# A change to a kernel

A Trainium2 kernel in raw Bass. Each change is traced through the code before it is run; then its result is given, and at the end why.

## The inputs

From the reference program:

~~~python
kernel_name = 'mk_flamingo_gated_d1_seqx_r8_b4b61e'
~~~

The reference program's inputs, by name, type and shape:

~~~text
x: float32 [16, 128, 128]
ctx_2048: float32 [16, 128, 256]
mask_BxS2_fk1: float32 [16, 128]
g_xattn: float32 [1]
g_ffn: float32 [1]
L0_xattn_W_src: float32 [256, 256]
L0_xattn_b_src: float32 [256]
L0_xattn_W_tgt: float32 [128, 128]
L0_xattn_b_tgt: float32 [128]
L0_xattn_W_out: float32 [128, 256]
L0_xattn_b_out: float32 [128]
L0_ffn_w1: float32 [8, 352, 128]
L0_ffn_w2: float32 [8, 128, 352]
L0_ffn_w3: float32 [8, 352, 128]
L0_ffn_new_w1: float32 [1, 352, 128]
L0_ffn_new_w2: float32 [1, 128, 352]
L0_ffn_new_w3: float32 [1, 352, 128]
L0_ffn_gate_weight: float32 [8, 128]
L0_ffn_new_gate_weight: float32 [1, 128]
L0_ffn_gate_bias: float32 [1]
~~~

## The kernel

This version passes the check below. Parts that the changes do not touch are left out, as marked.

~~~python
from contextlib import ExitStack
import concourse.bass as bass
from concourse import mybir
ALU = mybir.AluOpType
ACT = mybir.ActivationFunctionType
AX = mybir.AxisListType
F32 = mybir.dt.float32
BF16 = mybir.dt.bfloat16
I32 = mybir.dt.int32
F32R = mybir.dt.float32r
P = 128
NB = 16
D = 128
FC = 2
H, HD = 8, 16
HP = 32
UN = 4
NG = NB // UN
GT = UN * P
NE, HID = 9, 352
# ... lines 21 to 23 left out
HH, RH = H // 2, P // 2
NT = 2 * NB + NE - 1
TR, YR = 8, 16
PARTS = [slice(0, 4), slice(4, 8), slice(8, 12), slice(12, 14), slice(14, 16)]
RW = D + 2
SUMMED = 2
BY_DVE, BY_POOL, BY_PE, ALL_PE = (0, 1), 2, 3, 4
C_ID, C_WEIGHT = D, D + 1
CAP = NB * P + P
EARLY = (TR, TR)
TILES = EARLY + (NT - sum(EARLY),)
PACK, SHIFT = TR // 2, NE
# ... lines 36 to 39 left out
TOP_EPS = 1e-20
# ... lines 41 to 53 stand in the diff
        def ps(name, shape):
            return ctx.enter_context(nc.psum_tensor(name, shape, F32))
        def sem(name):
            return ctx.enter_context(nc.semaphore(name))
        fst, cst = sb("fst", [P, sum(FIRST.values())]), sb("cst", [P, sum(CONSTS.values())])
        row_cst, part = sb("row_cst", [1, sum(ROW_CONSTS.values())]), {}
        for whole, widths in ((fst, FIRST), (cst, CONSTS), (row_cst, ROW_CONSTS)):
            at = 0
            for name, width in widths.items():
                part[name] = whole[:, at:at + width]
                at += width
        ident, head_rows = part["ident"], part["head_rows"]
# ... lines 66 to 78 stand in the diff
        qT = sb("qT", [P, (NB + 1) * P])
        vals, factors = sb("vals", [P, NB, H, HD + 1]), sb("factors", [P, NB, HD + 1])
        v_cur = sb("v_cur", [P, UN, H, HP])
# ... lines 82 to 90 stand in the diff
        key = sb("key", [P, UN, NE])
# ... lines 92 to 94 left out
        both = sb("both", [P, UN, NE], BF16)
# ... lines 96 to 99 left out
        stage = sb("stage", [P, 2, 2, UN, RW])
# ... lines 101 to 107 left out
        pads = sb("pads", [P, NE, RW])
# ... lines 109 to 114 stand in the diff
        kheads = sb("kheads", [P, HH, NB * P])
        ys = kheads[:].rearrange("p h t -> p (h t)")[:, 0:2 * NB * D].rearrange("p (b c d) -> p b c d", b=NB, c=2)
        chosen_rows = kheads[:].rearrange("p h t -> p (h t)")[:, 2 * NB * D:(2 + SUMMED) * NB * P].rearrange("p (s b t) -> p s b t", s=SUMMED, b=NB)
# ... lines 118 to 125 stand in the diff
        ps_a, ps_b = ps("ps_a", [P, GT]), ps("ps_b", [P, GT])
# ... lines 127 to 134 stand in the diff
        ld_w2, st_pad = sem("ld_w2"), sem("st_pad")
        ld_w13 = [sem(f"ld_w13_{n}") for n in range(NE // 3)]
        st_rows = [sem(f"st_rows{n}") for n in range(UN)]
        ld_tile = [sem(f"ld_tile{n}") for n in range(TR)]
# ... lines 139 to 141 left out
        x2_stored, x2_back, st_out = sem("x2_stored"), sem("x2_back"), sem("st_out")
        dve_chain, act_chain, pool_set, table_chain = sem("dve_chain"), sem("act_chain"), sem("pool_set"), sem("table_chain")
        scaled_w = sem("scaled_w")
# ... lines 145 to 147 left out
        v_mm, k_mm, q_mm, r_mm = sem("v_mm"), sem("k_mm"), sem("q_mm"), sem("r_mm")
        v_done, k_done, q_done, r_done = sem("v_done"), sem("k_done"), sem("q_done"), sem("r_done")
        kh_pool, kh_dve, kh_act, res_done, bias_set = sem("kh_pool"), sem("kh_dve"), sem("kh_act"), sem("res_done"), sem("bias_set")
        v_set, scores, lessened, prob = (sem(n) for n in ("v_set", "scores", "lessened", "prob"))
        pt_a, pt_b, pt_copied, pv, o_copied = sem("pt_a"), sem("pt_b"), sem("pt_copied"), sem("pv"), sem("o_copied")
# ... lines 153 to 160 stand in the diff
            "pad_set", "chosen", "ranked", "ranks_kept", "weighed", "label_set", "rows_known", "table_set"))
        x_turned, x_high, x_low, h1_mm, h3_mm, silu_done, hid_done = (sem(n) for n in (
            "x_turned", "x_high", "x_low", "h1_mm", "h3_mm", "silu_done", "hid_done"))
        hid_turned, hid_copied, y_mm, y_done, y_added = (sem(n) for n in ("hid_turned", "hid_copied", "y_mm", "y_done", "y_added"))
# ... lines 165 to 169 left out
        def routed(k, r, at):
            group, rest = divmod(k - at, UN)
            return group if r == at % UN and 0 <= group < NG else None
        def on(k, lag):
            return 0 <= k - lag < NB
# ... lines 175 to 187 left out
        def in_switch(k):
            return k == SWITCH
# ... lines 190 to 192 left out
        def _(sp):
            def load_x(n):
                sp.dma_start(xs[:, n * UN:(n + 1) * UN, :], x[:, n * UN:(n + 1) * UN, :]).then_inc(ld_x[n], 16)
            def load_ctx(j):
                cols = slice(j * GT, (j + 1) * GT)
                sp.dma_start(ctx_r[:, j % NCTX, :, :], ctxT[:, :, cols]).then_inc(ld_ctx[j], 16)
            def load_mask(j):
                cols = slice(j * GT, (j + 1) * GT)
                sp.dma_start(mask_b[:, cols], mask[cols].partition_broadcast(P)).then_inc(ld_msk[j], 16)
            def load_w13(n):
                sp.dma_start(w13_low[:, 3 * n:3 * n + 3].bitcast(F32), w13T[3 * n:3 * n + 3].rearrange("e p a b -> p e a b")).then_inc(ld_w13[n], 16)
            sp.dma_start(w_src[:], w_srcT).then_inc(ld_src, 16)
            load_ctx(0)
            sp.dma_start(w_tgt[:], w_tgtT).then_inc(ld_tgt, 16)
# ... lines 207 to 216 stand in the diff
            load_ctx(3)
# ... lines 218 to 226 left out
            sp.dma_start(w2[:], w2T.rearrange("e p a b -> p e a b")).then_inc(ld_w2, 16)
            sp.dma_start(y_rows.rearrange("(p n) d -> p n d", p=P), pads[:, 0:1, 0:D].to_broadcast([P, 2 * NB, D])).then_inc(st_zero, 16)
            out_tok = out.rearrange("b t d -> (b t) d").rearrange("(p n) d -> p n d", p=P)
            AHEAD = 4
# ... lines 231 to 237 stand in the diff
                    sp.wait_ge(st_rows[p], (NG - len(EARLY) + n) * 32)
# ... lines 239 to 247 left out
            for t in range(sum(EARLY), NT):
                sp.wait_ge(ids_cast, t + 1 - TR)
                sp.wait_ge(y_done, t + 1 - TR)
# ... lines 251 to 257 stand in the diff
            y_tok = y_rows.rearrange("(p n c) d -> p n c d", p=P, c=2)
            sp.wait_ge(x2_back, 16)
            for g, here in enumerate(PARTS):
                sp.dma_start(ys[:, here, :, :], y_tok[:, here, :, :]).then_inc(ld_y[g], 16)
# ... lines 262 to 269 left out
        def _(act):
# ... lines 271 to 275 left out
            def norm(j):
# ... lines 277 to 279 left out
                for b in range(UN):
                    at = j * UN + b
                    last = nc.scalar.activation(xn1[:, j % 2, b, :], xs[:, at, :], ACT.Identity, scale=rs1[:, at:at + 1], bias=off1[:, at:at + 1])
                last.then_inc(ln1, 1)
            def high(e):
                act.wait_ge(ld_w13[e // 3], 16)
                nc.scalar.copy(w13_high[:, e], w13_low[:, e].bitcast(F32)).then_inc(w_high, 1)
            norm(0)
            def scale_out():
# ... lines 289 to 295 stand in the diff
            act.wait_ge(ld_first, 16)
            for j in range(NG):
                act.wait_ge(xn1_turned, j + 1)
                act.wait_ge(r_mm, j + 1)
# ... lines 300 to 305 left out
                for h in range(KH_DVE, HH):
                    last = nc.scalar.activation(kheads[:, h, j * GT:(j + 1) * GT], kT[:, j % 2, :], ACT.Copy,
                                                scale=head_rows[:, h:h + 1])
# ... lines 309 to 314 stand in the diff
                act.wait_ge(lessened, 2 * k + half + 1)
# ... lines 316 to 321 left out
            def step(k, r, i):
                if on(k, 1):
# ... lines 324 to 326 left out
                    act.wait_ge(pt_a, b + 1)
# ... lines 328 to 334 stand in the diff
                if on(k, 1):
# ... lines 336 to 346 left out
            def sigmoid_exps(g):
# ... lines 348 to 350 left out
                nc.scalar.activation(sigs[:], logits[:], ACT.Exp, scale=-1.0).then_inc(sig_exp, 1)
            def turned_back(k):
# ... lines 353 to 360 stand in the diff
            def tile(k, r, i):
                if has(k, 0) and not in_switch(k):
# ... lines 363 to 365 left out
                    nc.scalar.copy(xg_high[:, r % 2, :], bank[6][:, 0:P]).then_inc(x_high, 1)
                if has(k, 1):
                    t, q = k - 1, (r - 1) % 2
                    act.wait_ge(h1_mm, t + 1)
# ... lines 370 to 377 stand in the diff
                    act.wait_ge(y_mm, t + 1)
                    if t >= YR:
                        act.wait_ge(st_y[t % YR], t // YR * 16)
                    nc.scalar.activation(yt[:, t % YR, :], bank[1 if is_last(t) else 5][:, 0:D], ACT.Copy, scale=xg[:, place, C_WEIGHT:C_WEIGHT + 1]).then_inc(y_done, 1)
# ... lines 382 to 394 left out
            nc.scalar.copy(chosen_rows[:, 0, PARTS[BY_POOL], :], sum_of(BY_POOL)).then_inc(last_out, 1)
            act.wait_ge(summed, ALL_PE + 1)
            nc.scalar.copy(xs[:, PARTS[ALL_PE], :], sum_of(ALL_PE)).then_inc(last_out, 1)
# ... lines 398 to 403 stand in the diff
            nc.gpsimd.memset(zero[:], 0)
# ... lines 405 to 409 left out
            def rstd(j):
                here = slice(j * UN, (j + 1) * UN)
# ... lines 412 to 422 left out
            for j in range(NG):
                pool.wait_ge(k_done, j + 2)
                for h in range(KH_POOL):
                    last = nc.gpsimd.tensor_tensor(kheads[:, h, j * GT:(j + 1) * GT], kT[:, j % 2, :],
                                                   head_rows[:, h:h + 1].to_broadcast([P, GT]), ALU.mult)
                last.then_inc(kh_pool, 1)
# ... lines 429 to 441 stand in the diff
                    if routed(k, r, 2 * UN + 1 + p) is not None:
                        scatter(routed(k, r, 2 * UN + 1 + p), p, (0,))
                if on(k, 3):
                    keep(k - 3)
# ... lines 446 to 451 stand in the diff
                nc.gpsimd.tensor_copy(stage[:, par, 1, place, 0:D], stage[:, par, 0, place, 0:D]).then_inc(kept, 1)
            def rstd2_of(b):
                q = b % 2
# ... lines 455 to 461 stand in the diff
                    pool.wait_ge(spaced, spaces[0])
# ... lines 463 to 518 left out
        def _(dve):
            links = [0]
            def link(ins):
                links[0] += 1
                ins.then_inc(dve_chain, 1)
                dve.wait_ge(dve_chain, links[0])
# ... lines 525 to 552 left out
            def low(e):
                dve.wait_ge(w_high, e + 1)
                nc.vector.tensor_tensor(w13_low[:, e], w13_low[:, e].bitcast(F32), w13_high[:, e].bitcast(F32), ALU.subtract).then_inc(w_low, 1)
            def spread(j):
                dve.wait_ge(k_done, j + 2)
# ... lines 558 to 563 stand in the diff
                nc.vector.tensor_tensor(vals[:, here, :, 0:HD], bank[0].rearrange("p (b h d) -> p b h d", b=UN, h=H),
                                        b_val[:].rearrange("p (h d) -> p h d", h=H).unsqueeze(1).to_broadcast([P, UN, H, HD]), ALU.add).then_inc(v_done, 1)
# ... lines 566 to 568 left out
                dve.wait_ge(k_mm, j + 1)
# ... lines 570 to 577 stand in the diff
                if j + 2 < NG:
                    stats(j + 2)
# ... lines 580 to 586 stand in the diff
                    low(j - 2)
# ... lines 588 to 605 left out
            def above_knee(g):
                knee = sigs[:, GZ:GZ + 1]
                route_link(g, "keys", nc.vector.tensor_scalar(over[:], sigs[:, 0:GZ], knee, knee, ALU.max, ALU.subtract))
                flat_key = key[:].rearrange("p b e -> p (b e)")
                route_link(g, "keys", nc.vector.scalar_tensor_tensor(flat_key, over[:], STRETCH, flat_key, ALU.mult, ALU.add))
                assert route_links["keys"] == LINKS["keys"]
# ... lines 612 to 614 left out
            def find_top(g):
                route_links.clear()
                for b in range(UN):
                    last = nc.vector.max(top[:, b, :], key[:, b, :])
                route_link(g, "choose", last)
                for b in range(UN):
                    last = nc.vector.max_index(top_at[:, b, :], top[:, b, :], key[:, b, :])
                route_link(g, "choose", last)
            def mark_top(g):
                last = nc.vector.tensor_tensor(choices[:], part["experts"].unsqueeze(1).unsqueeze(1).to_broadcast([P, 2, UN, NE]),
                                               top_at[:, :, 0:2].rearrange("p b c -> p c b").unsqueeze(3).to_broadcast([P, 2, UN, NE]), ALU.is_equal)
                route_link(g, "choose", last)
                assert route_links["choose"] == LINKS["choose"]
                if g >= 1:
                    dve.wait_ge(ranked, g)
                nc.vector.tensor_tensor(both[:], choices[:, 0, :, :], choices[:, 1, :, :], ALU.add).then_inc(chosen, 1)
# ... lines 631 to 636 left out
            def weigh(g):
                route_links.clear()
                dve.wait_ge(chosen, g + 1)
                route_link(g, "weigh", nc.vector.tensor_tensor(flat_of, flat_choices, of_choices(sigs[:, 0:GZ]), ALU.mult))
                route_link(g, "weigh", nc.vector.tensor_reduce(sel_sig[:], chosen_of[:], AX.X, ALU.add))
                route_link(g, "weigh", nc.vector.scalar_tensor_tensor(total[:], sel_sig[:, 0, :], TOP_EPS, sel_sig[:, 1, :], ALU.add, ALU.add))
                route_link(g, "weigh", nc.vector.reciprocal(total[:], total[:]))
                for p in range(UN):
                    if g >= 2:
                        dve.wait_ge(st_rows[p], (g - 1) * 32)
                nc.vector.scalar_tensor_tensor(stage[:, g % 2, :, :, C_WEIGHT], sel_sig[:], tgates[:, 1:2], total[:].unsqueeze(1).to_broadcast([P, 2, UN]),
                                               ALU.mult, ALU.mult).then_inc(weighed, 1)
                nc.vector.tensor_scalar(stage[:, g % 2, :, :, C_ID], part["first_ids"].rearrange("p (c b) -> p c b", c=2), 2.0 * UN * P * g, None, ALU.add)
                assert route_links["weigh"] == LINKS["weigh"]
# ... lines 651 to 654 left out
                route_link(g, "place", nc.vector.tensor_tensor(flat_slots, flat_choices, of_choices(ranked_row), ALU.mult))
                route_link(g, "place", nc.vector.tensor_reduce(slot_f[:], slots_of[:], AX.X, ALU.add))
# ... lines 657 to 663 left out
            def unturn(b, q):
# ... lines 665 to 670 left out
                nc.vector.tensor_tensor(upd[:, q, :].rearrange("p (h d) -> p h d", h=H), turned[:, :, 0:HD],
                                        rden[:, q, :].unsqueeze(2).to_broadcast([P, H, HD]), ALU.mult).then_inc(normed, 1)
            def norm2(b):
                q, par, place = b % 2, b // UN % 2, b % UN
# ... lines 675 to 686 stand in the diff
                                        placed[:, (g + 1) % 2, UN:UN + 1, :].to_broadcast([P, UN + 1, NE]), ALU.add).then_inc(ranks_kept, 1)
            def second(b):
# ... lines 689 to 698 stand in the diff
                nc.vector.bn_aggr(mv2[:, q, :], st2[:, q, :]).then_inc(var2, 1)
# ... lines 700 to 742 left out
            def count_tiles(n):
                if n == 0:
                    dve.wait_ge(ld_row, 16)
                spare = (P - 1) / 2 if n == len(EARLY) else -(P - 1) / 2
                rows = placed[0:1, (n + 1) % 2, UN, :]
                table_link(nc.vector.tensor_scalar(in_tiles[:], rows, spare, 1.0 / P, ALU.add, ALU.mult))
                table_link(nc.vector.scalar_tensor_tensor(tile_count[:], in_tiles[:], ROUNDER, part["first_tiles"][0:1], ALU.add, ALU.subtract))
                table_link(nc.vector.tensor_tensor(tiles_of[:], tile_count[:], used[:, 0:NE], ALU.subtract))
# ... lines 751 to 770 left out
            def table_used(n):
                tiles, first, by_expert = table_span(n)
                table_link(nc.vector.tensor_scalar(reach[:, 1:NE + 1], end[:], float(tiles), None, ALU.min))
                if n:
                    table_link(nc.vector.tensor_tensor(step_of[:], reach[:, 1:NE + 1], reach[:, 0:NE], ALU.subtract))
                    table_link(nc.vector.tensor_tensor(used[:, 0:NE], used[:, 0:NE], step_of[:], ALU.add))
                else:
                    table_link(nc.vector.tensor_tensor(used[:, 0:NE], reach[:, 1:NE + 1], reach[:, 0:NE], ALU.subtract))
# ... lines 779 to 793 left out
            def choose_rows(u, n):
                here = slice(u * UN, (u + 1) * UN)
                nc.vector.tensor_tensor(chosen_rows[:, n, here], part["rows_of"].unsqueeze(1).to_broadcast([P, UN, P]),
                                        apart[:, n, here].unsqueeze(2).to_broadcast([P, UN, P]), ALU.is_equal).then_inc(row_chosen, 1)
            def cast_ids(t, place, turn):
# ... lines 799 to 801 left out
                nc.vector.tensor_copy(ids_in[:, t % YR:t % YR + 1], xg[:, place, C_ID:C_ID + 1]).then_inc(ids_cast, 1)
            def high_in_switch(k, r):
# ... lines 804 to 830 stand in the diff
                    high_in_switch(k, r)
# ... lines 832 to 857 left out
            def between(k):
# ... lines 859 to 861 left out
                    norm2(NB - 1)
# ... lines 863 to 877 stand in the diff
                choose_rows(u, 1)
            dve.wait_ge(x2_back, 16)
            for u in BY_DVE:
                here = PARTS[u]
# ... lines 882 to 898 left out
        def _(pe):
# ... lines 900 to 925 left out
            def queries_and_rest(j):
                r = j % 2
                if j == 0:
# ... lines 929 to 942 stand in the diff
            for j in range(1, NG):
# ... lines 944 to 958 left out
            def step(k, r, i):
                if k == 0:
# ... lines 961 to 966 stand in the diff
                    pe.wait_ge(kh_act, NG + 2)
# ... lines 968 to 978 left out
                if on(k, 1):
                    b, q = k - 1, (r - 1) % 2
                    for half, done in enumerate((pt_a, pt_b)):
                        pe.wait_ge(prob, 2 * b + half + 1)
                        if after(b, 1):
                            pe.wait_ge(pt_copied, b * 2 - 1 + half)
# ... lines 985 to 991 stand in the diff
                    pe.wait_ge(v_set, b + 1)
                    if after(b, 1):
                        pe.wait_ge(o_copied, b)
                    for h in range(H):
                        pe.wait_ge(pt_copied, b * 2 + 1 + h // UN) if h % UN == 0 else None
                        row = HP * (h % UN)
# ... lines 998 to 1005 stand in the diff
                nc.tensor.matmul(ps_b[:, at:at + GZ], rows_below[:], sel, start=True, stop=False, skip_group_check=True)
                for n in range(1, UN):
                    nc.tensor.matmul(ps_b[:, at + n * NE:at + GZ], ones[:], sel[:, 0:(UN - n) * NE], start=False, stop=(n == UN - 1), skip_group_check=True)
                for b in range(UN):
                    last = nc.tensor.matmul(ps_b[:, at + GZ:at + GZ + NE], ones[:], both[:, b, :], start=(b == 0), stop=(b == UN - 1), skip_group_check=True)
                last.then_inc(ranked, 1)
            def keep_busy(free_bank, times):
                for n in range(times):
                    nc.tensor.matmul(bank[free_bank], ones[:], ones[:].unsqueeze(1).to_broadcast([P, UN, P]), start=True, stop=True)
            def turn_out(b):
# ... lines 1016 to 1018 left out
                if b >= 1:
                    pe.wait_ge(x2_done, (b - 1) * 2 + 1)
                for a in range(2):
# ... lines 1022 to 1055 stand in the diff
            turn_rows(NB + 1)
# ... lines 1057 to 1075 left out
            def tile(k, r, i):
                if has(k, 0):
                    pe.wait_ge(ld_tile[r], i * 16 + 16)
# ... lines 1079 to 1086 stand in the diff
                    pe.wait_ge(x_low, t + 1)
# ... lines 1088 to 1091 left out
                if has(k, 0):
                    if r % PACK == PACK - 1:
                        if r == TR - 1 and i < len(EARLY):
# ... lines 1095 to 1102 stand in the diff
                    into = bank[5]
# ... lines 1104 to 1122 left out
                if is_last(k - 1):
                    pe.wait_ge(hid_done, NT)
                    for c, c0 in enumerate(CH):
                        last = nc.tensor.transpose(bank[0][:, c * P:(c + 1) * P], hid[:, (NT - 1) % 2, c0:c0 + P], ident)
# ... lines 1127 to 1134 stand in the diff
            pe.wait_ge(hid_done, NT)
            pe.wait_ge(x2_back, 16)
            for u in (BY_PE, ALL_PE):
                flat = xs[:, PARTS[u], :].rearrange("p b d -> p (b d)")
                nc.tensor.matmul(sum_bank(u)[:, 0:flat.shape[1]], ident, flat, start=True, stop=False)
            for u, part_of in enumerate(PARTS):
                for n in range(SUMMED):
                    pe.wait_ge(row_chosen, n * UN + part_of.start // UN + 1)
                for b in range(part_of.start, part_of.stop):
                    here = sum_bank(u)[:, (b - part_of.start) * D:(b - part_of.start + 1) * D]
# ... lines 1145 to 1156 left out
def kernel(x, ctx_2048, mask_BxS2_fk1, g_xattn, g_ffn, L0_xattn_W_src, L0_xattn_b_src, L0_xattn_W_tgt, L0_xattn_b_tgt,
# ... lines 1158 to 1170 left out
    parts = {
# ... lines 1172 to 1181 left out
        "blocks": np.arange(NB),
        "gates": np.concatenate([g_xattn, g_ffn]),
# ... lines 1184 to 1189 stand in the diff
        "digits": np.tile(float(SHIFT) ** np.arange(PACK), NT // PACK),
        "rows_below": np.arange(P)[:, None] < np.arange(P)[None, :],
    }
    first, consts = (np.concatenate([np.broadcast_to(parts[n], (P, w)) for n, w in widths.items()], axis=1).astype(np.float32)
                     for widths in (FIRST, CONSTS))
    row_consts = np.concatenate([parts[n] for n in ROW_CONSTS]).astype(np.float32).reshape(1, -1)
    arrays = {
# ... lines 1197 to 1202 left out
        "w_srcT": split(np.asarray(L0_xattn_W_src).T),
        "w_tgtT": np.asarray(L0_xattn_W_tgt).T,
# ... lines 1205 to 1211 stand in the diff
    args = [nc.dram_tensor(k, v.shape, mybir.dt.from_np(v.dtype), kind="ExternalInput").ap() for k, v in arrays.items()]
    out = nc.dram_tensor("out_0", (NB, P, D), F32, kind="ExternalOutput").ap()
    x_rows = nc.dram_tensor("x_rows", (NE * CAP + P, RW), F32).ap()
    y_rows = nc.dram_tensor("y_rows", (2 * NB * P, D), F32).ap()
# ... lines 1216 to 1218 left out
~~~

## The check

Each version is built for the chip and then run in the instruction-level simulator with its race detector on. The run must end, and the outputs must be finite and agree with the reference within bounds. A version can fail by a data race, a semaphore race, a deadlock, NaN or inf, wrong values, a read of memory that it has not written, or a refusal by the build. The simulator fills memory that was never written with NaN and refuses most reads of bytes that still belong to an earlier tile.

## Change 1, to the kernel above

~~~diff
--- before.py
+++ after.py
@@ -41,13 +41,15 @@
 KNEE = 8.0
 FLOOR = -88.72
 STRETCH = 1024.0
-SWITCH = 3
-FIRST = {"ident": P, "head_rows": HH, "gates": 2, "b_key": 1, "b_qry": 1, "b_val": D}
+SWITCH = 2
+DE = D + NE
+WIDE = DE + NE
+FIRST = {"ident": P, "head_rows": HH, "gates": 2, "b_key": 1, "b_qry": 1, "b_val": D, "gate_w": NE, "b_out": 1}
 CONSTS = {"mask_t": NB, "b_res": D, "rows_below": P, "experts": NE, "first_rows": NE, "first_ids": 2 * UN, "nowhere": 1, "gate_b": NE, "rows_of": P, "blocks": NB}
 ROW_CONSTS = {"first_tiles": NE, "experts_upto": NE * NE, "tiles": NT, "digits": NT}
 ROUNDER = 1.5 * 2.0 ** 23
 NCTX, WARM = 3, 24
-def build(nc, x, ctxT, mask, first, consts, row_consts, w_srcT, w_tgtT, w_outT, w13T, w2T, gateT, x_rows, y_rows, out):
+def build(nc, x, ctxT, mask, first, consts, row_consts, w_srcT, w_tgtT, w_outT, w13T, w2T, w_outN, x_rows, y_rows, out):
     with ExitStack() as ctx:
         def sb(name, shape, dt=F32):
             return ctx.enter_context(nc.sbuf_tensor(name, shape, dt))
@@ -66,13 +68,15 @@
         gates, tgates = part["gates"], sb("tgates", [P, 2])
         w_src = sb("w_src", [P, FC, 2 * D])
         w_tgt = sb("w_tgt", [P, D])
-        w_out, w_outg = sb("w_out", [P, 2, D]), sb("w_outg", [P, 2, D])
+        w_out, w_outg = sb("w_out", [P, 2, D]), sb("w_outg", [P, 2, WIDE])
+        b_gate, c_gate = sb("b_gate", [P, NE]), sb("c_gate", [P, NE])
         b_key, b_qry, b_val = part["b_key"], part["b_qry"], part["b_val"]
         b_res, b_resg, mask_t = part["b_res"], sb("b_resg", [P, D]), part["mask_t"]
         bias_b = sb("bias_b", [P, NB * P], BF16)
         share = sb("share", [P, P], BF16)
         minus_half, minus_one, spare = sb("minus_half", [P, UN]), sb("minus_one", [P, UN]), sb("spare", [P, 3 * D], BF16)
-        xs = sb("xs", [P, NB, D])
+        xs, xz = sb("xs", [P, NB, D]), sb("xz", [P, NB, DE])
+        ext_raw, sd1 = sb("ext_raw", [P, NB, 2 * NE]), sb("sd1", [P, NB])
         st1, mv1 = sb("st1", [P, NB, 6]), sb("mv1", [P, NB, 2])
         ve1, rs1 = sb("ve1", [P, NB]), sb("rs1", [P, NB])
         less1, off1 = sb("less1", [P, NB]), sb("off1", [P, NB])
@@ -82,9 +86,9 @@
         less, probs = sb("less", [P, 2, H]), sb("probs", [P, 2, H, P])
         probsT = sb("probsT", [P, 2, H, P])
         oT = sb("oT", [P, 2, 2, P])
-        rden, upd, ulT = sb("rden", [P, 2, H]), sb("upd", [P, 2, D]), sb("ulT", [P, 2, 2, P])
-        st2, mv2, ve2, rs2 = sb("st2", [P, 2, 6]), sb("mv2", [P, 2, 2]), sb("ve2", [P, 2]), sb("rs2", [P, 2])
-        gate_w, gate_bb = sb("gate_w", [P, NE]), part["gate_b"]
+        rden, upd, ulT = sb("rden", [P, 2, H]), sb("upd", [P, 2, D]), sb("ulT", [P, 2, P])
+        st2, mv2, ve2, rs2 = sb("st2", [P, 2, 6]), sb("mv2", [P, 2, 2]), sb("ve2", [P, 2]), sb("rs2", [P, NB])
+        gate_bb = part["gate_b"]
         GZ = UN * NE
         z, logits, sigs = sb("z", [P, GZ]), sb("logits", [P, GZ + 1]), sb("sigs", [P, GZ + 1])
         over = sb("over", [P, GZ])
@@ -109,6 +113,10 @@
         ids_in = sb("ids_in", [P, YR], I32)
         xg, xg_high, xg_low, ids, zero = sb("xg", [P, TR, RW]), sb("xg_high", [P, 2, P], F32R), sb("xg_low", [P, 2, P], F32R), sb("ids", [P, YR], I32), sb("zero", [P, 1], I32)
         flat = [t[:].rearrange("p a h t -> p (a h t)") for t in (probs, probsT)]
+        w_nat, mean_w = flat[0][:, 0:2 * D], flat[0][:, 2 * D:2 * D + P]
+        xn1 = flat[1][:, 0:2 * GT].rearrange("p (r b d) -> p r b d", r=2, b=UN)
+        xn1T = flat[1][:, 2 * GT:4 * GT].rearrange("p (r t) -> p r t", r=2)
+        ext_x, ext_sum = (stage[:].rearrange("p a c b w -> p (a c b w)")[:, i * NB * NE:(i + 1) * NB * NE].rearrange("p (b e) -> p b e", b=NB) for i in range(2))
         gated, hid = (flat[0][:, i * 2 * HID:(i + 1) * 2 * HID].rearrange("p (r h) -> p r h", r=2) for i in range(2))
         hidT = flat[1][:, 0:2 * NC * P].rearrange("p (r c t) -> p r c t", r=2, c=NC)
         yt = vals[:].rearrange("p b h d -> p (b h d)")[:, 0:YR * D].rearrange("p (r d) -> p r d", r=YR)
@@ -118,8 +126,8 @@
         token, apart = sb("token", [P, SUMMED]), sb("apart", [P, SUMMED, NB])
         w13_high, w13_low = sb("w13_high", [P, NE, 2, HID], F32R), sb("w13_low", [P, NE, 2, HID], F32R)
         with ExitStack() as projections:
-            mask_b, ctx_r, xn1, xn1T, kT = (projections.enter_context(nc.sbuf_tensor(n, shape, F32)) for n, shape in (
-                ("mask_b", [P, NB * P]), ("ctx_r", [P, NCTX, FC, GT]), ("xn1", [P, 2, UN, D]), ("xn1T", [P, 2, GT]), ("kT", [P, 2, GT])))
+            mask_b, ctx_r, kT = (projections.enter_context(nc.sbuf_tensor(n, shape, F32)) for n, shape in (
+                ("mask_b", [P, NB * P]), ("ctx_r", [P, NCTX, FC, GT]), ("kT", [P, 2, GT])))
         w2 = sb("w2", [P, NE, NC, D])
         score_ps = ps("score_ps", [P, 2, H, P])
         pt_ps = ps("pt_ps", [P, 2, UN, P])
@@ -127,8 +135,10 @@
         bank = [score_ps[:, i // 2, UN * (i % 2):UN * (i % 2) + UN, :] for i in range(4)]
         bank += [pt_ps[:, 0, :, :], pt_ps[:, 1, :, :]]
         bank = [b.rearrange("p a t -> p (a t)") for b in bank] + [ps_a[:, :], ps_b[:, :]]
-        ld_src, ld_first, ld_rest, ld_tgt, ld_out, ld_gate, ld_row = (sem(n) for n in (
-            "ld_src", "ld_first", "ld_rest", "ld_tgt", "ld_out", "ld_gate", "ld_row"))
+        rest = score_ps[:, 1].rearrange("p h t -> p (h t)").rearrange("p (a c) -> p a c", a=2)[:, :, 0:2 * WIDE].rearrange("p a (b w) -> p a b w", b=2)
+        ext_ps = bank[4][:, 0:4 * NE]
+        ld_src, ld_first, ld_rest, ld_tgt, ld_out, ld_nat, ld_row = (sem(n) for n in (
+            "ld_src", "ld_first", "ld_rest", "ld_tgt", "ld_out", "ld_nat", "ld_row"))
         ones_set = sem("ones_set")
         ld_x = [sem(f"ld_x{n}") for n in range(NG)]
         ld_ctx, ld_msk = [sem(f"ld_ctx{n}") for n in range(NG)], [sem(f"ld_msk{n}") for n in range(NG)]
@@ -153,8 +163,10 @@
         o_turned, rdened, normed, ul_turned, ul_copied = (sem(n) for n in ("o_turned", "rdened", "normed", "ul_turned", "ul_copied"))
         o_mm, x2_done, eps_added, var2, rstd2, ln2 = (sem(n) for n in (
             "o_mm", "x2_done", "eps_added", "var2", "rstd2", "ln2"))
-        lg_mm, lg_kept, lg_ready, sig_exp, route_chain = (sem(n) for n in (
-            "lg_mm", "lg_kept", "lg_ready", "sig_exp", "route_chain"))
+        lg_scaled, lg_kept, lg_ready, sig_exp, route_chain = (sem(n) for n in (
+            "lg_scaled", "lg_kept", "lg_ready", "sig_exp", "route_chain"))
+        mean_set, mean_mm, centred, ext_mm, ext_kept, ext_chain, ext_done = (sem(n) for n in (
+            "mean_set", "mean_mm", "centred", "ext_mm", "ext_kept", "ext_chain", "ext_done"))
         spaced = sem("spaced")
         ids_cast, ids_copied, kept, w_high, w_low = sem("ids_cast"), sem("ids_copied"), sem("kept"), sem("w_high"), sem("w_low")
         pad_set, chosen, ranked, ranks_kept, weighed, label_set, rows_known, table_set = (sem(n) for n in (
@@ -207,10 +219,10 @@
             load_mask(0)
             load_ctx(1)
             load_mask(1)
+            sp.dma_start(w_nat[:], w_outN).then_inc(ld_nat, 16)
             load_x(2)
             load_ctx(2)
             load_mask(2)
-            sp.dma_start(gate_w[:], gateT).then_inc(ld_gate, 16)
             load_w13(0)
             load_x(3)
             sp.wait_ge(r_mm, 2 + NG - NCTX)
@@ -231,7 +243,7 @@
             for n in range(len(EARLY)):
                 if n == 1:
                     sp.wait_ge(x2_done, NB * 2 - 1)
-                    sp.dma_start(out.rearrange("b t d -> t b d"), xs[:]).then_inc(x2_stored, 16)
+                    sp.dma_start(out.rearrange("b t d -> t b d"), xz[:, :, 0:D]).then_inc(x2_stored, 16)
                 sp.wait_ge(rows_known, n + 1)
                 rows = [sp.value_load(row_of[0:1, n * TR + r:n * TR + r + 1], min_val=0, max_val=NE * CAP) for r in range(AHEAD)]
                 for p in range(UN):
@@ -251,7 +263,6 @@
                 row = sp.value_load(row_of[0:1, t:t + 1], min_val=0, max_val=NE * CAP)
                 sp.dma_start(xg[:, t % TR, :], x_rows[bass.ds(row, P), :]).then_inc(ld_tile[t % TR], 16)
             sp.wait_ge(x2_stored, 16)
-            sp.wait_ge(ln2, NB)
             sp.dma_start(xs[:], out_tok).then_inc(x2_back, 16)
             for place in range(YR):
                 sp.wait_ge(st_y[place], len(range(place, NT - SUMMED, YR)) * 16)
@@ -289,7 +300,10 @@
                 act.wait_ge(ld_out, 16)
                 nc.scalar.activation(tgates[:], gates[:], ACT.Tanh).then_inc(act_chain, 1)
                 act.wait_ge(act_chain, 1)
-                nc.scalar.activation(w_outg[:], w_out[:], ACT.Copy, scale=tgates[:, 0:1]).then_inc(scaled_w, 1)
+                nc.scalar.activation(w_outg[:, :, 0:D], w_out[:], ACT.Copy, scale=tgates[:, 0:1])
+                act.wait_ge(ext_mm, 1)
+                nc.scalar.activation(c_gate[:], ext_ps[:, 3 * NE:4 * NE], ACT.Copy, scale=tgates[:, 0:1])
+                nc.scalar.activation(w_outg[:, :, D:DE], ext_ps[:, NE:3 * NE].rearrange("p (a e) -> p a e", a=2), ACT.Copy, scale=tgates[:, 0:1]).then_inc(scaled_w, 1)
             def scale_bias():
                 act.wait_ge(ld_rest, 16)
                 nc.scalar.activation(b_resg[:], b_res[:], ACT.Copy, scale=tgates[:, 0:1]).then_inc(scaled_w, 1)
@@ -309,6 +323,8 @@
                 last.then_inc(kh_act, 1)
                 if j == 0:
                     scale_bias()
+                act.wait_ge(r_mm, j + 3)
+                nc.scalar.copy(ext_raw[:, j * UN:(j + 1) * UN, :].rearrange("p (a b) e -> p a b e", a=2), rest[:, :, :, D:WIDE]).then_inc(ext_kept, 1)
                 for e in ((), (0, 1), (2, 3), (4, 5, 6))[j]:
                     high(e)
             def exps(k, r, half):
@@ -328,7 +344,7 @@
                     nc.scalar.copy(probsT[:, q, 0:UN, :], pt_ps[:, 0, :, :]).then_inc(pt_copied, 1)
                     act.wait_ge(pt_b, b + 1)
                     nc.scalar.copy(probsT[:, q, UN:H, :], pt_ps[:, 1, :, :]).then_inc(pt_copied, 1)
-                if on(k, 2) or on(k, 3):
+                if on(k, 2):
                     turned_back(k)
                 if on(k, 0):
                     exps(k, r, 0)
@@ -353,8 +369,7 @@
                 act.wait_ge(ul_turned, k - 1)
                 if k >= 4:
                     act.wait_ge(o_mm, min(k - 3, NB))
-                low, high = 0 if on(k, 2) else 1, 2 if on(k, 3) else 1
-                nc.scalar.copy(ulT[:, k % 2, low:high, :], ps_b[:, low * P:high * P].rearrange("p (a t) -> p a t", a=high - low)).then_inc(ul_copied, 1)
+                nc.scalar.copy(ulT[:, k % 2, :], ps_b[:, 0:P]).then_inc(ul_copied, 1)
             turns(step)
             nc.scalar.preload_act_table(ACT.Silu)
             turned_back(NB + 1)
@@ -370,8 +385,6 @@
                     if t >= 2:
                         act.wait_ge(hid_done, t - 1)
                     nc.scalar.activation(gated[:, q, :], bank[q][:, 0:HID], ACT.Silu).then_inc(silu_done, 1)
-                if k == SWITCH - 1:
-                    turned_back(NB + 2)
                 if has(k, 3) and not in_switch(k):
                     t, place = k - 3, (r - 3) % TR
                     turn = i if r >= 3 else i - 1
@@ -398,6 +411,7 @@
         @block.gpsimd
         def _(pool):
             nc.gpsimd.memset(ones[:], 1.0).then_inc(ones_set, 1)
+            nc.gpsimd.memset(mean_w[:], 1.0 / P).then_inc(mean_set, 1)
             nc.gpsimd.memset(minus_half[:], -0.5)
             nc.gpsimd.memset(minus_one[:], -1.0)
             nc.gpsimd.memset(share[:], 1.0 / RH)
@@ -429,13 +443,15 @@
                 if j + 2 < NG:
                     rstd(j + 2)
                 pool.wait_ge(r_done, j + 2)
-                here = xs[:, j * UN:(j + 1) * UN, :]
+                here = xz[:, j * UN:(j + 1) * UN, 0:D]
                 nc.gpsimd.tensor_tensor(here, here, b_resg[:].unsqueeze(1).to_broadcast([P, UN, D]), ALU.add).then_inc(res_done, 1)
             def step(k, r, i):
                 if on(k, 0):
                     if after(k, UN):
                         pool.wait_ge(pv, k - UN + 1)
                     nc.gpsimd.tensor_tensor(v_cur[:, r, :, 0:HD + 1], vals[:, k, :, :], factors[:, k:k + 1, :].to_broadcast([P, H, HD + 1]), ALU.mult).then_inc(v_set, 1)
+                if k == 0:
+                    logits_of_rest()
                 if on(k, 3):
                     rstd2_of(k - 3)
                 for p in range(UN):
@@ -446,6 +462,15 @@
                 for p in range(UN):
                     if routed(k, r, 2 * UN + 1 + p) is not None:
                         scatter(routed(k, r, 2 * UN + 1 + p), p, (1,))
+            def logits_of_rest():
+                pool.wait_ge(ext_kept, NG)
+                nc.gpsimd.tensor_tensor(sd1[:], ve1[:], rs1[:], ALU.mult).then_inc(ext_chain, 1)
+                pool.wait_ge(ext_chain, 1)
+                nc.gpsimd.tensor_tensor(ext_x[:], ext_raw[:, :, NE:2 * NE], sd1[:].unsqueeze(2).to_broadcast([P, NB, NE]), ALU.mult).then_inc(ext_chain, 1)
+                pool.wait_ge(ext_chain, 2)
+                nc.gpsimd.tensor_tensor(ext_sum[:], ext_x[:], ext_raw[:, :, 0:NE], ALU.add).then_inc(ext_chain, 1)
+                pool.wait_ge(ext_chain, 3)
+                nc.gpsimd.tensor_tensor(xz[:, :, D:DE], ext_sum[:], c_gate[:].unsqueeze(1).to_broadcast([P, NB, NE]), ALU.add).then_inc(ext_done, 1)
             def keep(b):
                 par, place = b // UN % 2, b % UN
                 pool.wait_ge(ln2, b + 1)
@@ -455,7 +480,7 @@
                 pool.wait_ge(var2, b + 1)
                 nc.gpsimd.tensor_scalar(ve2[:, q:q + 1], mv2[:, q, 1:2], LN_EPS, None, ALU.add).then_inc(eps_added, 1)
                 pool.wait_ge(eps_added, b + 1)
-                nc.gpsimd.tensor_tensor(rs2[:, q:q + 1], ve2[:, q:q + 1], minus_half[:, 0:1], ALU.pow).then_inc(rstd2, 1)
+                nc.gpsimd.tensor_tensor(rs2[:, b:b + 1], ve2[:, q:q + 1], minus_half[:, 0:1], ALU.pow).then_inc(rstd2, 1)
             spaces = [0]
             def space(n):
                 if spaces[0]:
@@ -558,6 +583,11 @@
                 for h in range(KH_POOL, KH_DVE):
                     last = nc.vector.tensor_scalar(kheads[:, h, j * GT:(j + 1) * GT], kT[:, j % 2, :], head_rows[:, h:h + 1], None, ALU.mult)
                 last.then_inc(kh_dve, 1)
+            def centre_gate():
+                gate_c = w_outg[:, 0, DE:WIDE]
+                dve.wait_ge(mean_mm, 1)
+                link(nc.vector.tensor_tensor(gate_c, part["gate_w"], ext_ps[:, 0:NE], ALU.subtract))
+                nc.vector.tensor_scalar(b_gate[:], gate_c, part["b_out"], float(P), ALU.mult, ALU.mult).then_inc(centred, 1)
             for j in range(NG):
                 r, here, cols = j % 2, slice(j * UN, (j + 1) * UN), slice(j * GT, (j + 1) * GT)
                 dve.wait_ge(v_mm, j + 1)
@@ -570,8 +600,10 @@
                 dve.wait_ge(kh_pool, j + 1)
                 dve.wait_ge(kh_act, j + 1)
                 nc.vector.scalar_tensor_tensor(kT[:, r, :], bank[1], b_key[:, 0:1], mask_b[:, cols], ALU.add, ALU.mult).then_inc(k_done, 1)
+                if j == 0:
+                    centre_gate()
                 dve.wait_ge(q_mm, j + 1)
-                nc.vector.scalar_tensor_tensor(qT[:, cols], bank[2], b_qry[:, 0:1], mask_b[:, cols], ALU.add, ALU.mult).then_inc(q_done, 1)
+                nc.vector.scalar_tensor_tensor(qT[:, cols], bank[7], b_qry[:, 0:1], mask_b[:, cols], ALU.add, ALU.mult).then_inc(q_done, 1)
                 mask_bias(j)
                 if j == 0:
                     from_consts()
@@ -580,7 +612,8 @@
                 if j + 1 == NG:
                     spread(j)
                 dve.wait_ge(r_mm, j + 3)
-                nc.vector.tensor_tensor(xs[:, here, :], bank[3].rearrange("p (b d) -> p b d", b=UN), xs[:, here, :], ALU.add).then_inc(r_done, 1)
+                nc.vector.tensor_tensor(xz[:, here, 0:D].rearrange("p (a b) d -> p a b d", a=2), rest[:, :, :, 0:D],
+                                        xs[:, here, :].rearrange("p (a b) d -> p a b d", a=2), ALU.add).then_inc(r_done, 1)
                 if j + 1 < NG:
                     spread(j)
                 if j >= 2:
@@ -675,12 +708,14 @@
                 dve.wait_ge(rstd2, b + 1)
                 if b >= 2 * UN:
                     dve.wait_ge(st_rows[place], (b // UN - 1) * 32)
-                nc.vector.scalar_tensor_tensor(stage[:, par, 0, place, 0:D], xs[:, b, :], mv2[:, q, 0:1], rs2[:, q:q + 1].to_broadcast([P, D]),
+                nc.vector.scalar_tensor_tensor(stage[:, par, 0, place, 0:D], xz[:, b, 0:D], mv2[:, q, 0:1], rs2[:, b:b + 1].to_broadcast([P, D]),
                                                ALU.subtract, ALU.mult).then_inc(ln2, 1)
             def logits_of(g):
-                dve.wait_ge(lg_mm, g * UN + UN)
-                nc.vector.tensor_tensor(z[:].rearrange("p (b e) -> p b e", b=UN), ps_b[:, 3 * P:3 * P + GZ].rearrange("p (b e) -> p b e", b=UN),
-                                        gate_bb[:].unsqueeze(1).to_broadcast([P, UN, NE]), ALU.add).then_inc(lg_kept, 1)
+                dve.wait_ge(rstd2, g * UN + UN)
+                here, by_batch = slice(g * UN, (g + 1) * UN), z[:].rearrange("p (b e) -> p b e", b=UN)
+                nc.vector.tensor_tensor(by_batch, xz[:, here, D:DE], rs2[:, here].unsqueeze(2).to_broadcast([P, UN, NE]), ALU.mult).then_inc(lg_scaled, 1)
+                dve.wait_ge(lg_scaled, g + 1)
+                nc.vector.tensor_tensor(by_batch, by_batch, gate_bb[:].unsqueeze(1).to_broadcast([P, UN, NE]), ALU.add).then_inc(lg_kept, 1)
             def keep_ranks(g):
                 dve.wait_ge(ranked, g + 1)
                 nc.vector.tensor_tensor(placed[:, g % 2], ps_b[:, 3 * P + GZ:3 * P + 2 * GZ + NE].rearrange("p (b e) -> p b e", e=NE),
@@ -689,10 +724,11 @@
                 q = b % 2
                 if b == 0:
                     dve.wait_ge(res_done, NG)
+                    dve.wait_ge(ext_done, 1)
                 dve.wait_ge(o_mm, b + 1)
-                nc.vector.tensor_tensor(xs[:, b, :], ps_b[:, 2 * P:3 * P], xs[:, b, :], ALU.add).then_inc(x2_done, 1)
+                nc.vector.tensor_tensor(xz[:, b, :], ps_b[:, 2 * P:3 * P + NE], xz[:, b, :], ALU.add).then_inc(x2_done, 1)
                 dve.wait_ge(x2_done, b * 2 + 1)
-                nc.vector.bn_stats(st2[:, q, :], xs[:, b, :]).then_inc(x2_done, 1)
+                nc.vector.bn_stats(st2[:, q, :], xz[:, b, 0:D]).then_inc(x2_done, 1)
                 dve.wait_ge(x2_done, b * 2 + 2)
                 if b >= 2:
                     dve.wait_ge(ln2, b - 1)
@@ -804,27 +840,23 @@
                 dve.wait_ge(x_turned, k + 1)
                 dve.wait_ge(h3_mm, k - 1)
                 nc.vector.tensor_copy(xg_high[:, r % 2, :], bank[6][:, 0:P]).then_inc(x_high, 1)
-            def result_in_switch(t):
-                dve.wait_ge(y_mm, t + 1)
-                nc.vector.tensor_scalar(yt[:, t, :], bank[5][:, 0:D], xg[:, t, C_WEIGHT:C_WEIGHT + 1], None, ALU.mult).then_inc(y_done, 1)
             def turned_in_switch(t):
                 dve.wait_ge(hid_turned, t + 1)
                 nc.vector.tensor_copy(hidT[:, t % 2, :, :], bank[4][:, 0:NC * P].rearrange("p (c t) -> p c t", c=NC)).then_inc(hid_copied, 1)
             def within(k):
                 if k == SWITCH:
                     table_rows(1)
-                    result_in_switch(k - 3)
                     turned_in_switch(k - 2)
                     add_one(NG - 1)
+                if k == 3:
+                    above_knee(NG - 1)
                 if k == 4:
-                    above_knee(NG - 1)
+                    mark_top(NG - 1)
                 if k == 5:
-                    mark_top(NG - 1)
-                if k == 6:
                     keep_ranks(NG - 1)
                     place_rows(NG - 1)
                     label_rows(NG - 1)
-                if k == 9:
+                if k == 8:
                     table_rows(2)
             def tile(k, r, i):
                 if in_switch(k):
@@ -863,15 +895,15 @@
                 if k == SWITCH - 1:
                     logits_of(NG - 1)
                     clamp(NG - 1)
+                if k == 3:
+                    find_top(NG - 1)
                 if k == 4:
-                    find_top(NG - 1)
+                    weigh(NG - 1)
                 if k == 5:
-                    weigh(NG - 1)
+                    table_used(1)
                 if k == 6:
-                    table_used(1)
+                    count_tiles(2)
                 if k == 7:
-                    count_tiles(2)
-                if k == 8:
                     pass_tiles(2)
             tile_turns(tile, between)
             for u in range(NB // UN):
@@ -929,14 +961,29 @@
                     pe.wait_ge(ld_tgt, 16)
                 pe.wait_ge(xn1_copied, j + 2)
                 pe.wait_ge(q_done, j + 1)
-                nc.tensor.matmul(bank[2], w_tgt[:], xn1T[:, r, :], start=True, stop=True).then_inc(q_mm, 1)
+                nc.tensor.matmul(bank[7], w_tgt[:], xn1T[:, r, :], start=True, stop=True).then_inc(q_mm, 1)
+                if j == 0:
+                    gate_products()
                 pe.wait_ge(scaled_w, 1)
                 pe.wait_ge(r_done, j + 1)
+                if j >= 1:
+                    pe.wait_ge(ext_kept, j)
                 for b in range(UN):
-                    last = nc.tensor.matmul(bank[3][:, b * P:(b + 1) * P], xn1T[:, r, b * P:(b + 1) * P], w_outg[:, 0, :], start=True, stop=True)
+                    last = nc.tensor.matmul(rest[:, b // 2, b % 2, :], xn1T[:, r, b * P:(b + 1) * P], w_outg[:, 0, :], start=True, stop=True)
                 last.then_inc(r_mm, 1)
+            def gate_mean():
+                pe.wait_ge(ld_first, 16)
+                pe.wait_ge(mean_set, 1)
+                nc.tensor.matmul(ext_ps[:, 0:NE], mean_w[:], part["gate_w"], start=True, stop=True).then_inc(mean_mm, 1)
+            def gate_products():
+                pe.wait_ge(centred, 1)
+                pe.wait_ge(ld_nat, 16)
+                for a in range(2):
+                    nc.tensor.matmul(ext_ps[:, (a + 1) * NE:(a + 2) * NE], w_nat[:, a * D:(a + 1) * D], w_outg[:, 0, DE:WIDE], start=True, stop=True)
+                nc.tensor.matmul(ext_ps[:, 3 * NE:4 * NE], mean_w[:], b_gate[:], start=True, stop=True).then_inc(ext_mm, 1)
             values(0)
             keys(0)
+            gate_mean()
             turn_x(0)
             values(1)
             queries_and_rest(0)
@@ -961,6 +1008,7 @@
                     pe.wait_ge(q_done, NG + 1)
                 if k == 1:
                     pe.wait_ge(r_done, NG + 1)
+                    pe.wait_ge(ext_kept, NG)
                 if k == UN:
                     pe.wait_ge(kh_pool, NG + 2)
                     pe.wait_ge(kh_dve, NG)
@@ -985,7 +1033,7 @@
                         for h in range(UN):
                             last = nc.tensor.transpose(pt_ps[:, half, h, :], probs[:, q, half * UN + h, :], ident)
                         last.then_inc(done, 1)
-                if on(k, 2) or on(k, 3):
+                if on(k, 2):
                     turn_rows(k)
                 if on(k, 1):
                     b, q, place = k - 1, (r - 1) % 2, (r - 1) % UN
@@ -998,8 +1046,8 @@
                         last = nc.tensor.matmul(ps_a[row:row + HP, (h // UN) * P:(h // UN + 1) * P], v_cur[:, place, h, :], probsT[:, q, h, :],
                                                 start=True, stop=True, tile_position=(0, row))
                     last.then_inc(pv, 1)
-                if on(k, 2) or on(k, 3):
-                    gate_and_out(k)
+                if on(k, 2):
+                    out_product(k)
             def rank(g):
                 pe.wait_ge(chosen, g + 1)
                 sel, at = both[:].rearrange("p b e -> p (b e)"), 3 * P + GZ
@@ -1022,34 +1070,21 @@
                     last = nc.tensor.transpose(ps_b[:, a * P:(a + 1) * P], oT[:, b % 2, a, :], ident)
                 last.then_inc(o_turned, 1)
             def turn_rows(k):
-                if on(k, 2):
-                    if k >= 2 * UN and k % UN == 0:
-                        keep_busy(2 * ((k - 1) % 2), 8 if k == 3 * UN else 5)
-                    pe.wait_ge(normed, k - 1)
-                    if routed(k, k % UN, 2 * UN) is not None:
-                        rank(routed(k, k % UN, 2 * UN))
-                    last = nc.tensor.transpose(ps_b[:, 0:P], upd[:, k % 2, :], ident)
-                if on(k, 3):
-                    b = k - 3
-                    pe.wait_ge(ln2, b + 1)
-                    if not on(k, 2):
-                        pe.wait_ge(x2_done, NB * 2 - 1)
-                    last = nc.tensor.transpose(ps_b[:, P:2 * P], stage[:, b // UN % 2, 0, b % UN, 0:D], ident)
-                last.then_inc(ul_turned, 1)
-            def gate_and_out(k):
+                if k >= 2 * UN and k % UN == 0:
+                    keep_busy(2 * ((k - 1) % 2), 8 if k == 3 * UN else 5)
+                pe.wait_ge(normed, k - 1)
+                if routed(k, k % UN, 2 * UN) is not None:
+                    rank(routed(k, k % UN, 2 * UN))
+                nc.tensor.transpose(ps_b[:, 0:P], upd[:, k % 2, :], ident).then_inc(ul_turned, 1)
+            def out_product(k):
                 pe.wait_ge(ul_copied, k - 1)
-                if on(k, 3):
-                    at = 3 * P + (k - 3) % UN * NE
-                    nc.tensor.matmul(ps_b[:, at:at + NE], ulT[:, k % 2, 1, :], gate_w[:], start=True, stop=True).then_inc(lg_mm, 1)
-                if on(k, 2):
-                    nc.tensor.matmul(ps_b[:, 2 * P:3 * P], ulT[:, k % 2, 0, :], w_outg[:, 1, :], start=True, stop=True).then_inc(o_mm, 1)
+                nc.tensor.matmul(ps_b[:, 2 * P:3 * P + NE], ulT[:, k % 2, :], w_outg[:, 1, 0:DE], start=True, stop=True).then_inc(o_mm, 1)
             pe.wait_ge(v_done, NG + 1)
             pe.wait_ge(k_done, NG + 1)
             pe.wait_ge(kh_pool, 2 + 2)
             pe.wait_ge(kh_dve, 2)
             pe.wait_ge(kh_act, 2 + 2)
             pe.wait_ge(bias_set, 1 + 2)
-            pe.wait_ge(ld_gate, 16)
             turns(step)
             turn_out(NB - 1)
             keep_busy(0, 5)
@@ -1079,8 +1114,6 @@
                     if k >= 1:
                         pe.wait_ge(x_low, k)
                     nc.tensor.transpose(bank[6][:, 0:P], xg[:, r, 0:D], ident).then_inc(x_turned, 1)
-                if in_switch(k):
-                    gate_and_out(NB + 2)
                 if has(k, 1):
                     t, q = k - 1, (r - 1) % 2
                     e = expert_of(k - 1)
@@ -1095,8 +1128,6 @@
                             pe.wait_ge(table_set, i + 2)
                         unpack_next(i, r // PACK + 1)
                     expert_of(k)
-                if k == SWITCH - 1:
-                    turn_rows(NB + 2)
                 if has(k, 3):
                     t3, q3 = k - 3, (r - 3) % 2
                     e3 = expert_of(k - 3)
@@ -1127,8 +1158,8 @@
                     last.then_inc(hid_turned, 1)
             def between(k):
                 if k == 0:
-                    gate_and_out(NB + 1)
-                if k == 5:
+                    out_product(NB + 1)
+                if k == 4:
                     rank(NG - 1)
             tile_turns(tile, between)
             pe.wait_ge(ranks_kept, NG)
@@ -1184,6 +1215,8 @@
         "b_key": np.asarray(L0_xattn_b_src)[0:D, None],
         "b_qry": np.asarray(L0_xattn_b_tgt)[:, None],
         "b_val": np.asarray(L0_xattn_b_src)[D:2 * D],
+        "gate_w": np.concatenate([L0_ffn_gate_weight, L0_ffn_new_gate_weight], axis=0).T,
+        "b_out": np.asarray(L0_xattn_b_out)[:, None],
         "b_res": L0_xattn_b_out,
         "mask_t": np.asarray(mask_BxS2_fk1).T,
         "gate_b": np.concatenate([np.zeros(NE - 1, np.float32), L0_ffn_gate_bias]),
@@ -1205,7 +1238,7 @@
         "w_outT": split(np.asarray(L0_xattn_W_out).T),
         "w13T": np.stack([ew1.transpose(0, 2, 1), ew3.transpose(0, 2, 1)], axis=2),
         "w2T": w2_rows.reshape(NE, NC, P, D).transpose(0, 2, 1, 3),
-        "gateT": np.concatenate([L0_ffn_gate_weight, L0_ffn_new_gate_weight], axis=0).T,
+        "w_outN": np.asarray(L0_xattn_W_out),
     }
     arrays = {"in_" + k: np.ascontiguousarray(v) for k, v in arrays.items()}
     nc = bacc.Bacc("TRN2", target_bir_lowering=False, num_devices=1)
~~~

### Trace

1. In diff order: SWITCH becomes 2; DE=137, WIDE=146; gate_w and b_out enter `fst`. w_outg widens; b_gate, c_gate, xz, ext_raw and sd1 appear; ulT halves; rs2 grows to NB. w_nat and mean_w alias probs; xn1 and xn1T alias probsT; ext_x and ext_sum alias stage. `rest` takes banks 2 and 3, ext_ps bank 4, and the query product bank 7. SP loads w_nat, stores xz and drops the ln2 wait. ACT scales the new columns and copies ext_raw. Pool builds xz[..., D:DE]. DVE centres the gate and adds 137 columns. PE gains gate_mean and gate_products and loses the normalised-row transpose. The last group's routing moves one turn earlier. The host adds gate_w, b_out and w_outN.

2. Algebra. mean_w is 1/128, so ext_ps[0:9] is each gate column's mean, and gate_c is the centred gate. `w_nat[:, a*D:(a+1)*D]` as lhsT has outputs on partitions and inputs on columns, giving W_out[:, half].T @ gate_c, shape [128, 9]. `b_gate` is gate_c*b_out*128, and mean_w sums it back to the bias term. Columns D:DE are tanh-scaled; columns DE:WIDE stay raw, so multiplying xn1 @ gate_c by sd1=(var+eps)*rstd yields x @ gate_c, the mean vanishing against a centred column. The attention half adds through `w_outg[:, 1, 0:DE]`. Finally rs2 times the total plus gate_bb is the logit of the normalised row. The values agree up to fp32 rounding.

3. Bank widths. Two 146-wide pieces make 292 of 512 fp32 in each of banks 2 and 3. `rest[:, b // 2, b % 2, :]` places b=0,1 in bank 2 and b=2,3 in bank 3. The output product occupies ps_b 256:393; rank starts at 384+36=420 and ends at 465. All fit. The new matmuls are single start/stop products, so a cleared written bit hurts no open group; rank's accumulations are issued together.

4. Could startup form a cycle? PE: keys(0), gate_mean, turn_x(0), values(1), query product 0, gate_products, then scaled_w. DVE centres after k_done of group 0 and before waiting q_mm; mean_mm comes from an earlier PE instruction. ACT's scale_out waits ext_mm, which PE issues before waiting scaled_w. The scale_out call is left out; the ACT loop's opening waits suggest the xn1T copy sits there, but that order is not printed. No printed cycle appears.

5. Group j of the rest. PE waits r_done j+1 and, from j=1, ext_kept j. At j=1 that means DVE finished group 0 and ACT copied once; at j=3, three copies. ACT and DVE both wait r_mm j+3: 3 for j=0, 6 for j=3. ACT does its kheads work before this wait, so DVE's kh_act wait is not held by its own later consumer. low(0) at j=2 needs high(0), which ACT issues in j=1. This closes on the printed lines.

6. Does anything order the two readers of `rest`? No: DVE reads columns 0:D and ACT reads D:WIDE after the same r_mm. The bytes are disjoint, and both are reads. The Trainium skill's PSUM page says that two different engines reading one bank and quadrant together raise a collision on hardware. Under a checker that enforces this for read pairs, this would be a race. The earlier code gives a calibration: lg_mm lets logits_of read ps_b from column 384 while the next PE instruction writes 256:384 of the same bank, with no printed wait on that read before the write. That suggests byte-based checking but does not prove it. This remains the main doubt.

7. Aliases. w_nat and mean_w are read last before ext_mm, which ACT awaits before it reaches exps into probs. xn1T is read last by r_mm=6, awaited by ACT before it writes probsT at k=1. ext_x and ext_sum fit in 288 of stage's 2080 floats; norm2(0) writes stage after rstd2, behind x2_done, behind ext_done. Thus Pool's scratch reads finish first.

8. New readers of w_outg: PE reads all 146 columns of half 0. Columns 137:146 have centred; the others have scaled_w, incremented by the last in-order ACT write. Half 1's last nine columns are unwritten, but out_product stops at DE. c_gate reaches Pool behind ext_kept NG, later in ACT order. gate_w and b_out reach DVE through mean_mm, itself after ld_first.

9. Is bank 7 free for step use? PE waits q_done NG+1 at k=0. Score banks 2 and 3 are first rewritten at k=1, after r_done NG+1 and ext_kept NG. The bank used by turn_x is left out, so its separation from banks 4 and 7 is not shown.

10. Steps: turn_rows(2) makes ul_turned 1, turned_back(2) waits 1, out_product waits ul_copied 1. A middle k=8 uses 7; k=17 uses 16. The ulT slot at k=4 waits o_mm 1, from k=2. All NB+2 halves are removed on both ACT and PE. second(0) additionally waits ext_done; bn_stats uses only D columns.

11. logits_of(0) waits rstd2 4, whose last increment follows var2 of row 3. Each rs2 column is now separate. lg_scaled g+1 orders the in-place bias add. In the tail, logits_of(3) is at k=1, above_knee at 3 and find_top just after it, mark_top at 4 then weigh, rank at PE's between(4), keep_ranks at 5, table_used at 5, count_tiles at 6, pass_tiles at 7, table_rows(2) at 8. Their producer order survives the shift.

12. SWITCH=2 leaves result t=-1 impossible, hence its removal. DVE handles x_high for tile 2 and hidT for tile 0. It waits h3_mm 1 for tile 0 before reusing xg_high slot 0. PE already issued that at k=1. ACT skips the matching work through in_switch.

13. SP's removed ln2 wait: norm2 now reads xz, not xs. The old xs readers precede x2_done and the store wait, so reloading xs has no remaining row reader to overwrite.

14. SBUF size. The projection overlay loses 8192 bytes. xz adds 8768, ext_raw 1152, sd1 64, w_outg 144, the two gate tiles 72, rs2 56 and b_out 4; ulT loses 1024. The net of these sizes is a growth of 1044 bytes per partition if the overlay is still the tail maximum; the full total cannot be formed.

15. The riskiest new access is ACT's `rest` copy beside DVE's read. r_mm closes production before both reads, and r_done plus ext_kept close reuse. Only a read-read bank checker would object. Left-out bank choices and call placement carry smaller doubts; a pass is forecast.

Verdict before the run: it passes the check (chance of passing: 70 in 100).

### Result

The version failed with a data race.

~~~text
PsumBankConflict: PSUM bank conflict (core 0): DVE READ(score_ps) and the earlier Activation READ(score_ps) both use PSUM bank 2, partitions 0-31, and nothing orders them: the earlier instruction is Activation instruction #22 and engine DVE is only synchronized with Activation instructions through #14.
Prior Instruction I-786 : ACT TensorCopy wait:S[r_mm]>=3 out=[dt.float32@ext_raw_set:[[288, 128], [1, 72]]] in=[dt.float32@score_ps_set+1152:[[2048, 128], [512, 2], [146, 2], [1, 18]]]  update:S[ext_kept]++1
Current Instruction I-2273 : DVE TensorTensor wait:S[r_mm]>=3 out=[dt.float32@xz_set:[[2192, 128], [137, 4], [1, 128]]] in=[dt.float32@score_ps_set+1024:[[2048, 128], [512, 2], [146, 2], [1, 128]], dt.float32@xs_set:[[2048, 128], [1, 512]]] op=AluOpType.add  update:S[r_done]++1
~~~

## Trying a fix

Step 6 found this fault: I-786, the `ext_raw` copy, and I-2273, the `xz` add, both wait only `r_mm` >= 3 and both read bank 2. DVE knows Activation through #14, not #22; the repair must order the two reads in every group.

~~~diff
--- before.py
+++ after.py
@@ -613,4 +613,5 @@
                     spread(j)
                 dve.wait_ge(r_mm, j + 3)
+                dve.wait_ge(ext_kept, j + 1)
                 nc.vector.tensor_tensor(xz[:, here, 0:D].rearrange("p (a b) d -> p a b d", a=2), rest[:, :, :, 0:D],
                                         xs[:, here, :].rearrange("p (a b) d -> p a b d", a=2), ALU.add).then_inc(r_done, 1)
~~~

ACT's copy of group j raises `ext_kept` to j + 1, so DVE reads banks 2 and 3 only afterwards. No printed line makes that copy wait for group j's `r_done`, and the next copy needs an `r_mm` that PE withholds until DVE has read, so neither deadlock nor counting race is expected. The remaining risk is a hidden conflict in bank 7, where `turn_rows` lost its `ln2` wait and `keep_ranks` still reads. Chance of passing: 77 in 100.

The patched version passed the check.

The pass confirms that ordering DVE's read after Activation's copy clears the conflict; the patched version was not run on a chip. The patch cures the fault: in all four groups the copy of columns D:WIDE comes before the addition. It also makes DVE's addition wait for what ACT does before that copy in the group, the `kheads` copies among it, and it keeps every part of the change. The feared conflict in bank 7 did not show.

## Why change 1 failed

The deciding rule, from the Trainium skill's PSUM page, is that two engines' accesses to one bank and quadrant must be ordered, reads included. Before the change only DVE's addition into `xs` read the product of the rest on the printed lines, in `bank[3]`, so a wait on `r_mm` was enough.

A run of the failing version on a chip could go wrong: that page reports the collision error and wrong data for overlapping ScalarE and VectorE reads, on disjoint columns too. This kernel's timing on a chip was not run.

The trace in hindsight. Step 6 found the exact pair and stated the hardware rule, but set against it "The bytes are disjoint, and both are reads" and a guess about the checker. The check as printed lists data races and does not name PSUM bank conflicts; the message shows that the detector reports them, read pairs included.

Its calibration was unsound. The old `logits_of` read might have been ordered by other waits of DVE and PE, and where `logits_of` sits in the DVE stream for the groups before the last is left out. That code therefore showed nothing about byte-based checking.

Step 5 showed that PE's reuse is guarded by `r_done` and `ext_kept`. Those waits do not order the two consumers against each other. Step 15 named the pair again as the riskiest access, but let the forecast rest on the checker passing over two reads.

To carry over. When a change gives a second engine an access to a PSUM bank, a read included, find what orders it against the other engine's accesses in each quadrant they share; a common wait on the producer does not order them, and disjoint columns do not make that order unnecessary.
